# A change to a kernel

A Trainium2 kernel in raw Bass. Each change is traced through the code before it is run; then its result is given, and at the end why.

## The inputs

From the reference program:

~~~python
kernel_name = 'mk_prb_d2_jaxref_r8_e4f409'
~~~

The reference program's inputs, by name, type and shape:

~~~text
L0_attn_x: float32 [16, 512, 128]
L0_attn_Wq: float32 [128, 128]
L0_attn_Wk: float32 [128, 128]
L0_attn_Wv: float32 [128, 128]
L0_attn_Wo: float32 [128, 128]
L0_attn_W_down_kv: float32 [128, 32]
L0_attn_W_up_k: float32 [32, 128]
L0_attn_W_up_v: float32 [32, 128]
L0_ffn_g1: float32 [128]
L0_ffn_w_qkv: float32 [128, 384]
L0_ffn_w_o: float32 [128, 128]
L0_ffn_g2: float32 [128]
L0_ffn_w_router: float32 [128, 8]
L0_ffn_w1: float32 [8, 128, 256]
L0_ffn_w2: float32 [8, 256, 128]
L1_attn_w_qkv: float32 [128, 3072]
L1_attn_w_out: float32 [1024, 128]
L1_attn_ln_g: float32 [128]
L1_attn_ln_b: float32 [128]
L1_attn_mem_beta: float32 [1, 16, 1, 1]
L1_ffn_weight: float32 [128, 128]
L1_ffn_bias: float32 [128]
~~~

## The kernel

This version passes the check below. Parts that the changes do not touch are left out, as marked.

~~~python
from contextlib import ExitStack
import numpy as np
import concourse.bass as bass
from concourse import mybir
F32 = mybir.dt.float32
BF16 = mybir.dt.bfloat16
I32 = mybir.dt.int32
U32 = mybir.dt.uint32
ALU = mybir.AluOpType
ACT = mybir.ActivationFunctionType
AX = mybir.AxisListType
P = 128
NB, S, D = 16, 512, 128
NC = S // P
NT = NB * S // P
H, HD = 16, 8
NG = H // 4
E, TOPK, FF = 8, 2, 256
# ... lines 19 to 34 left out
def fold_weights(nc, c, W):
    with ExitStack() as ctx:
        sb = lambda n, s, d=F32: ctx.enter_context(nc.sbuf_tensor(n, s, d))
        sem = lambda n: ctx.enter_context(nc.semaphore(n))
# ... lines 39 to 94 left out
def front(nc, c, W, nb, K=4):
    with ExitStack() as ctx:
        sb = lambda n, s, d=F32: ctx.enter_context(nc.sbuf_tensor("fr_" + n, s, d))
        sems = []
        def sem(n):
            sems.append(ctx.enter_context(nc.semaphore("fr_" + n)))
# ... lines 101 to 115 left out
        turned, turned_cp, pa, qa_cp, ka_cp, va_cp = (sem(n) for n in "turned turned_cp pa qa_cp ka_cp va_cp".split())
        pb, roped_ps, roped, vb_cp, squared, normsq, nmax = (sem(n) for n in "pb roped_ps roped vb_cp squared normsq nmax".split())
        part1, rest1, part2, part3, stored = (sem(n) for n in "part1 rest1 part2 part3 stored".split())
# ... lines 119 to 126 left out
        with nc.Fori(0, nb // K) as i:
            clear(nc, sems)
            with nc.Block() as block:
                @block.sync
                def _(sp):
                    for k in range(K):
                        sp.dma_start(x[:, k], c["x"][bass.ds(i * K + k, 1)].rearrange("o (c p) d -> p (o c) d", p=P)).then_inc(x_in[k // 2], 16)
                    n = 0
                    for first in range(0, K, 2):
                        two = (first, first + 1)
                        for k in two:
                            sp.wait_ge(normed, k + 1)
                            sp.dma_start(c["xn_d"][bass.ds(i * K + k, 1)].rearrange("o (c p) d -> p (o c) d", p=P), xn[:, k]).then_inc(stored, 16)
                            n += 1
                        for k in two:
                            for a in range(2):
                                sp.wait_ge((va_cp, vb_cp)[a], k + 1)
                                sp.dma_start(c["v_d"][bass.ds((i * K + k) * 2 + a, 1)].rearrange("o p f -> p (o f)"),
                                             v[:, k, a].rearrange("p c f -> p (c f)")).then_inc(stored, 16)
                                n += 1
                        for k in two:
                            for t in range(4):
                                sp.wait_ge(part3, 4 * k + t + 1)
                                dst = c["parts_d"][bass.ds((i * K + k) * 4 + t, 1)].rearrange("o s p f -> p (o s) f")
                                sp.dma_start(dst[:, 0:3], parts[:, k, t]).then_inc(stored, 16)
                                n += 1
                                if t % 2 == 0:
                                    sp.dma_start(dst[:, 3:5], parts[:, k, t, 0:2]).then_inc(stored, 16)
                                    n += 1
                    sp.wait_ge(stored, 16 * n)
                @block.gpsimd
                def _(pool):
                    step = [0]
                    def link(ins):
                        step[0] += 1
                        ins.then_inc(p_step, 1)
                        pool.wait_ge(p_step, step[0])
# ... lines 164 to 196 left out
                def _(pe):
                    def turn(k):
# ... lines 199 to 203 left out
                        for n in range(2):
                            for j in range(NC):
                                ins = pe.transpose(ps[:, B + n, j * P:(j + 1) * P], (xn, hn)[n][:, k, j, :], W["ident"][:])
                            ins.then_inc(turned, 1)
# ... lines 208 to 247 left out
                def _(act):
                    heads = lambda bank: ps[:, bank, :].rearrange("p (c h d) -> p c h d", c=NC, d=HD)
                    values = lambda k, a: v[:, k, a, :, 0:H * (HD + 1)].rearrange("p c (h e) -> p c h e", e=HD + 1)[:, :, :, 0:HD]
                    def take_rows(k):
                        for n in range(2):
                            act.wait_ge(turned, 2 * k + n + 1)
                            act.copy((xnT, hnT)[n][:, k], ps[:, 4 * (k % 2) + n, :]).then_inc(turned_cp, 1)
# ... lines 255 to 262 left out
                    def first_parts(k):
                        act.wait_ge(qa_cp, k + 1)
                        act.copy(parts[:, k, 0, 0], qk[:, k, 0]).then_inc(part1, 1)
                        act.wait_ge(ka_cp, k + 1)
                        act.copy(parts[:, k, 1, 0], qk[:, k, 1]).then_inc(part1, 1)
# ... lines 268 to 271 left out
                        for t in range(2):
                            act.wait_ge(roped, 2 * k + t + 1)
                            act.copy(parts[:, k, 2 + t, 0], qk[:, k, 2 + t]).then_inc(part1, 1)
# ... lines 275 to 286 left out
                def _(dve):
                    step = [0]
                    def link(ins):
                        step[0] += 1
                        ins.then_inc(v_step, 1)
                        dve.wait_ge(v_step, step[0])
# ... lines 293 to 341 left out
def attend(nc, c, W, nb):
    with ExitStack() as ctx:
        sb = lambda n, s, d=F32: ctx.enter_context(nc.sbuf_tensor("at_" + n, s, d))
        sems = []
        def sem(n):
            sems.append(ctx.enter_context(nc.semaphore("at_" + n)))
# ... lines 348 to 370 left out
        stored, v_step, p_step = (sem(n) for n in "stored v_step p_step".split())
# ... lines 372 to 391 left out
        for G, e in enumerate(groups):
# ... lines 393 to 416 left out
        with nc.Fori(0, nb // KB) as i:
            clear(nc, sems)
            with nc.Block() as block:
                @block.sync
                def _(sp):
                    def operand(dst, bb, t, rot, h0, nh, sem_):
# ... lines 423 to 455 left out
                    for a in range(2 * KB):
                        sp.dma_start(v[:, a // 2, a % 2].rearrange("p c f -> p (c f)"),
                                     c["v_d"][bass.ds(i * (2 * KB) + a, 1)].rearrange("o p f -> p (o f)")).then_inc(v_in, 16)
# ... lines 459 to 465 left out
                    for bb in range(KB):
                        for a in range(2):
                            last = max(n for n, j in enumerate(jobs) if j[0] == "OT" and j[2][:2] == ("AT"[a], bb))
                            sp.wait_ge(job_read, last + 1)
                            sp.dma_start(c["on_d"][bass.ds((i * KB + bb) * 2 + a, 1)].rearrange("o p f -> p (o f)"),
                                         on[:, bb, a].rearrange("p c f -> p (c f)")).then_inc(stored, 16)
                    sp.wait_ge(stored, 16 * 2 * KB)
                @block.gpsimd
                def _(pool):
                    step = [0]
                    def link(ins):
                        step[0] += 1
                        ins.then_inc(p_step, 1)
                        pool.wait_ge(p_step, step[0])
# ... lines 480 to 565 left out
                def _(act):
                    for n in range(LAST):
# ... lines 568 to 582 left out
                        for what in (plan[n - 1] if n else []):
                            if what[0] == "PV" and what[3][-1] == NC - 1:
# ... lines 585 to 588 left out
                                act.copy(oT[:, G % 2], ps[:, PV, :]).then_inc(ot_cp, 1)
                @block.vector
                def _(dve):
                    step = [0]
                    def link(ins):
                        step[0] += 1
                        ins.then_inc(v_step, 1)
                        dve.wait_ge(v_step, step[0])
# ... lines 597 to 635 left out
def tail(nc, c, W, nb, K=4):
    with ExitStack() as ctx:
        sb = lambda n, s, d=F32: ctx.enter_context(nc.sbuf_tensor("tl_" + n, s, d))
        sems = []
        def sem(n):
            sems.append(ctx.enter_context(nc.semaphore("tl_" + n)))
# ... lines 642 to 646 left out
        lg, ex, pr = sb("lg", [P, K, NC, E]), sb("ex", [P, K, NC, E]), sb("pr", [P, K, NC, E])
# ... lines 648 to 651 left out
        hdone, logit, lsub, lexp, probd, stored, v_step, p_step = (sem(n) for n in "hdone logit lsub lexp probd stored v_step p_step".split())
        flat = lambda ap: ap.rearrange("p c d -> p (c d)")
        with nc.Fori(0, nb // K) as i:
            clear(nc, sems)
            with nc.Block() as block:
                @block.sync
                def _(sp):
                    seq = lambda t, k: t[bass.ds(i * K + k, 1)].rearrange("o (c p) d -> p (o c) d", p=P)
                    for k in range(K):
                        for a in range(2):
                            sp.dma_start(flat(on[:, k, a]), c["on_d"][bass.ds((i * K + k) * 2 + a, 1)].rearrange("o p f -> p (o f)")).then_inc(loaded[k], 16)
                        sp.dma_start(x[:, k], seq(c["x"], k)).then_inc(loaded[k], 16)
                        sp.dma_start(xn[:, k], seq(c["xn_d"], k)).then_inc(loaded[k], 16)
                    for k in range(K):
                        sp.wait_ge(x1d, k + 1)
                        sp.dma_start(seq(c["x1_d"], k), x1[:, k]).then_inc(stored, 16)
                        sp.wait_ge(hdone, k + 1)
                        sp.dma_start(seq(c["h_d"], k), hs[:, k]).then_inc(stored, 16)
                    for k in range(K):
                        sp.wait_ge(xfd, k + 1)
                        sp.dma_start(seq(c["xf_d"], k), xf[:, k]).then_inc(stored, 16)
                    for k in range(K):
                        sp.wait_ge(probd, k + 1)
                        sp.dma_start(c["pr_d"][:, bass.ds(i * K + k, 1)].rearrange("p o c e -> p (o c) e"), pr[:, k]).then_inc(stored, 16)
                    sp.wait_ge(stored, 64 * K)
# ... lines 677 to 712 left out
                def _(act):
                    for k in range(K):
                        for a in range(2):
                            act.wait_ge(on_t, 2 * k + a + 1)
                            act.copy(onT[:, k, a], ps[:, 2 * k + a, :]).then_inc(on_cp, 1)
                    for k in range(K):
                        act.wait_ge(xft, k + 1)
                        act.copy(xfT[:, k], ps[:, 2 * k, :]).then_inc(xfc, 1)
                    for k in range(K):
                        act.wait_ge(lsub, k + 1)
                        act.activation(ex[:, k], lg[:, k], ACT.Exp).then_inc(lexp, 1)
                @block.vector
                def _(dve):
                    step = [0]
                    def link(ins):
                        step[0] += 1
                        ins.then_inc(v_step, 1)
                        dve.wait_ge(v_step, step[0])
# ... lines 731 to 754 left out
                    for k in range(K):
# ... lines 756 to 758 left out
                        dve.tensor_tensor(pr[:, k], ex[:, k], bc(sc[:, k, 4], E), ALU.mult).then_inc(probd, 1)
def bound_flag(nc, W, nb):
    with ExitStack() as ctx:
        sb = lambda n, s, d=F32: ctx.enter_context(nc.sbuf_tensor("bf_" + n, s, d))
        pb, m, row = sb("pb", [H, nb]), sb("m", [H, 2]), sb("row", [1, 1])
        ps = ctx.enter_context(nc.psum_tensor("bf_ps", [P, 512], F32))
        step, turned = ctx.enter_context(nc.semaphore("bf_step")), ctx.enter_context(nc.semaphore("bf_turned"))
        with nc.Block() as block:
            @block.vector
            def _(dve):
                pairs = W["nmax"][:, 0:2 * nb].rearrange("p (b t) -> p b t", t=2)
                dve.tensor_tensor(pb[:], pairs[:, :, 0], pairs[:, :, 1], ALU.mult).then_inc(step, 1)
                dve.wait_ge(step, 1)
                dve.tensor_reduce(m[:, 0:1], pb[:], AX.X, ALU.max).then_inc(step, 1)
                dve.wait_ge(turned, 1)
                dve.tensor_reduce(row[:], ps[0:1, 0:H], AX.X, ALU.max).then_inc(step, 1)
                dve.wait_ge(step, 3)
                dve.tensor_scalar(row[:], row[:], LIMIT * LIMIT, None, ALU.is_lt).then_inc(step, 1)
                dve.wait_ge(step, 4)
                dve.tensor_scalar(W["flag"][:], row[:], -1.0, 1.0, ALU.mult, ALU.add).then_inc(step, 1)
                dve.wait_ge(step, 5)
            @block.tensor
            def _(pe):
                pe.wait_ge(step, 2)
                pe.transpose(ps[0:1, 0:H], m[:, 0:1], W["ident"][0:H, 0:H]).then_inc(turned, 1)
def attend_any(nc, c, W, nb):
    with ExitStack() as ctx:
        sb = lambda n, s, d=F32: ctx.enter_context(nc.sbuf_tensor("an_" + n, s, d))
        sems = []
        def sem(n):
            sems.append(ctx.enter_context(nc.semaphore("an_" + n)))
# ... lines 790 to 801 left out
        x_in, turned, turned_cp, proj, k_cp, qv_cp, masked = (sem(n) for n in "x_in turned turned_cp proj k_cp qv_cp masked".split())
        scored, clipped, reduced, maxed, exped = (sem(n) for n in "scored clipped reduced maxed exped".split())
        transposed, evacuated, pv, ot_cp, ot_t = (sem(n) for n in "transposed evacuated pv ot_cp ot_t".split())
        zeroed, inverted, weighed, on_t, on_cp, projo, based, added, stored = (
            sem(n) for n in "zeroed inverted weighed on_t on_cp projo based added stored".split())
        S0, TP0, OT, OTT, M0, M1 = 0, 2, 4, 5, 6, 7
        LAST = UNITS + 14
        def wait(eng, s, n):
            if n > 0:
                eng.wait_ge(s, n)
        with nc.Fori(0, nb) as i:
            clear(nc, sems)
            with nc.Block() as block:
                @block.sync
                def _(sp):
# ... lines 817 to 820 left out
                    sp.dma_start(seq(c["h_d"]), hs[:]).then_inc(stored, 16)
                    sp.wait_ge(stored, 16)
# ... lines 823 to 831 left out
                def _(pe):
# ... lines 833 to 835 left out
                    ins.then_inc(turned, 1)
# ... lines 837 to 882 left out
                def _(act):
                    wait(act, turned, 1)
                    act.copy(xnT[:], ps[:, 0, :]).then_inc(turned_cp, 1)
                    wait(act, proj, 1)
                    act.copy(q[:], ps[:, 2, :]).then_inc(qv_cp, 1)
# ... lines 888 to 891 left out
                    for t in range(LAST):
# ... lines 893 to 903 left out
                        if m == 0 and 0 <= g < NG:
                            wait(act, pv, g + 1)
                            wait(act, ot_t, g)
                            act.copy(oT[:], ps[:, OT, :]).then_inc(ot_cp, 1)
                    wait(act, on_t, 1)
                    act.copy(onT[:], ps[:, M0, :]).then_inc(on_cp, 1)
# ... lines 910 to 941 left out
def route(nc, c, W, R):
    with ExitStack() as ctx:
        sb = lambda n, s, d=F32: ctx.enter_context(nc.sbuf_tensor("rt_" + n, s, d))
        sem = lambda n: ctx.enter_context(nc.semaphore(n))
# ... lines 946 to 953 left out
        ones, before = sb("ones", [P, P]), sb("before", [P, P])
        restart = sb("restart", [P, NE])
        cnt, need = sb("cnt", [P, 3, E]), sb("need", [P, E])
        thr, cand, bits, add = sb("thr", [P, E], I32), sb("cand", [P, 3, E], I32), sb("bits", [P, 3, E], I32), sb("add", [P, E], I32)
# ... lines 958 to 967 left out
        s_in, step, counted, scanned = sem("rt_in"), sem("rt_step"), sem("rt_counted"), sem("rt_scanned")
        cnt_ready, bit_step, ranked = sem("rt_cnt_ready"), sem("rt_bit_step"), sem("rt_ranked")
        hot, placed, copied, turned, gated = sem("rt_hot"), sem("rt_placed"), sem("rt_copied"), sem("rt_turned"), sem("rt_gated")
# ... lines 971 to 987 left out
        def _(dve):
            n = [0]
            def link(ins):
                n[0] += 1
                ins.then_inc(step, 1)
                dve.wait_ge(step, n[0])
# ... lines 994 to 1059 left out
            dve.wait_ge(turned, 1)
            link(dve.tensor_copy(R["rows"][0:HALF], ps[0:HALF, 6, 0:64].rearrange("p (m k) -> p m k", k=2)[:, 0:2 * E, :]))
        @block.tensor
        def _(pe):
            pe.wait_ge(step, 1)
# ... lines 1065 to 1067 left out
            for k, marked in enumerate((equal, keep)):
                pe.wait_ge(*((step, 10) if k == 0 else (scanned, 1)))
# ... lines 1070 to 1083 left out
            ins.then_inc(turned, 1)
def experts(nc, c, W, R):
    with ExitStack() as ctx:
        sb = lambda n, s, d=F32: ctx.enter_context(nc.sbuf_tensor("ex_" + n, s, d))
        sem = lambda n: ctx.enter_context(nc.semaphore(n))
# ... lines 1089 to 1095 left out
        turned, turned_cp, hidden, relued, out, scaled, summed = (sem("ex_turned"), sem("ex_turned_cp"), sem("ex_hidden"),
# ... lines 1097 to 1104 left out
        def _(pool):
            for m in range(2 * E):
                pool.indirect_dma_start(xe[0:HALF, m, :], None, c["xf_d"].rearrange("b s d -> (b s) d"),
                                        bass.IndirectOffsetOnAxis(rows[0:HALF, m, 0:1], 0)).then_inc(fetched[m // 2], 16)
                pool.indirect_dma_start(ge[0:HALF, m, :], None, c["gate_d"],
                                        bass.IndirectOffsetOnAxis(rows[0:HALF, m, 1:2], 0)).then_inc(fetched[m // 2], 16)
# ... lines 1111 to 1119 left out
        def _(pe):
            for e in range(E):
# ... lines 1122 to 1127 left out
                ins.then_inc(turned, 1)
# ... lines 1129 to 1144 left out
        def _(act):
            for e in range(E):
                b = e % 2
                act.wait_ge(turned, e + 1)
                act.copy(xeT[:, b], ps[:, b, 0:CAP]).then_inc(turned_cp, 1)
# ... lines 1150 to 1159 left out
B1, SEG, DH = 4, 32, 64
NSEG = S // SEG
PER = 4
BG = NB // B1
PAIRS = H // 2
# ... lines 1165 to 1174 left out
def scale_factors(nc, c, V):
    with ExitStack() as ctx:
        sb = lambda n, s, d=F32: ctx.enter_context(nc.sbuf_tensor("sf_" + n, s, d))
        sem = lambda n: ctx.enter_context(nc.semaphore(n))
# ... lines 1179 to 1193 left out
        step, stat, fact, used = sem("sf_step"), sem("sf_stat"), sem("sf_fact"), sem("sf_used")
        pe_s, act_s, halves = sem("sf_pe"), sem("sf_act"), sem("sf_halves")
        loads = [(V["wqkv"][:], c["w1qkv"]), (V["wout"][:], c["wout"].rearrange("(j p) d -> p j d", p=P)),
                 (V["g"][:], c["ln_g"]), (V["b"][:], c["ln_b"]), (V["bias"][:], c["bias"]), (raw[:], c["beta"]),
                 (V["ident"][:], c["ident"]), (V["cos"][:], c["cos1"]), (V["sin"][:], c["sin1"]), (mask[:], c["mask1"]),
# ... lines 1199 to 1201 left out
        K = NT // NL
# ... lines 1203 to 1212 left out
        def _(pool):
# ... lines 1214 to 1220 left out
            for n in range(NL):
                pool.wait_ge(stat, n + 1)
                pool.tensor_tensor(rstd[:], ve[:], half[:], ALU.pow).then_inc(fact, 1)
# ... lines 1224 to 1236 left out
        def _(dve):
            n_ = [0]
            def link(ins):
                n_[0] += 1
                ins.then_inc(step, 1)
                dve.wait_ge(step, n_[0])
            for n in range(NL):
# ... lines 1244 to 1250 left out
                dve.tensor_scalar(ve[:], mv[:, :, 1], 1e-5, None, ALU.add).then_inc(stat, 1)
# ... lines 1252 to 1254 left out
                dve.wait_ge(fact, n + 1)
# ... lines 1256 to 1282 left out
            link(quantize(dve, link, V["wq"][:], wT[:], V["qs"][:, 1:2], tmp[:], mag[:]))
def scan(nc, c, V, out, nseg):
    with ExitStack() as ctx:
        sb = lambda n, s, d=F32: ctx.enter_context(nc.sbuf_tensor("sc_" + n, s, d))
        sems = []
        def sem(n):
            sems.append(ctx.enter_context(nc.semaphore("sc_" + n)))
            return sems[-1]
        ht, xn, xnn = sb("ht", [P, 2, BG, D]), sb("xn", [P, BG, D]), sb("xnn", [P, BG, D])
        y, hb = sb("y", [P, 2, BG, D]), sb("hb", [P, 2, BG, D])
        st, mv, sc = sb("st", [P, BG, 6]), sb("mv", [P, BG, 2]), sb("sc", [P, 4, BG])
        tq, mq, xq = sb("tq", [P, BG, D]), sb("mq", [P, BG, D]), sb("xq", [P, BG, D], BF16)
        xT, xqT = sb("xT", [P, 2, S]), sb("xqT", [P, 2, S], BF16)
        uu = V["uu"]
        sig = [sb("sq", [P, 4, S]), sb("sk", [P, 4, S])]
# ... lines 1298 to 1304 stand in the diff
        mx, sm = sb("mx", [P, GH]), sb("sm", [P, 4, GH])
        rk, rq = sb("rk", [P, GH]), sb("rq", [P, GH])
# ... lines 1307 to 1313 stand in the diff
        o_seg = out.rearrange("(g f) (s i) d -> f s i g d", f=B1, i=SEG)
        def wait(eng, name, n):
            if n > 0:
                eng.wait_ge(G[name], n)
        flat = lambda ap: ap.rearrange("p g d -> p (g d)")
        by_pos = lambda ap: ap.rearrange("p (n i) -> p n i", i=SEG)
        table = lambda name, q: V[name][:, q].unsqueeze(1).broadcast_to([P, S // SEG, SEG])
        def linker(eng):
            count = [0]
            def link(ins):
                count[0] += 1
                ins.then_inc(G["step"], 1)
                eng.wait_ge(G["step"], count[0])
            return link
        def load(sp, seg, j):
            for f in range(B1):
                sp.dma_start(ht[32 * f:32 * f + 32, j % 2], h_seg[f, bass.ds(seg, 1)].rearrange("o i g d -> (o i) g d")).then_inc(G[f"h_in{j % 2}"], 16)
        def wait_h(eng, j):
            wait(eng, f"h_in{j % 2}", 64 * max(1, (j + 1) // 2))
        def moments(dve, link, j, n, k):
# ... lines 1334 to 1336 left out
            else:
                wait(dve, "xn_d", n)
# ... lines 1339 to 1344 left out
            dve.tensor_scalar(sc[:, 2 * k], mv[:, :, 1], 1e-5, None, ALU.add).then_inc(G["stat"], 1)
        def root(pool, n, k):
            wait(pool, "stat", 2 * (n - 1) + k + 1)
            pool.tensor_tensor(sc[:, 2 * k + 1], sc[:, 2 * k], V["mhalf"][:, 0:BG], ALU.pow).then_inc(G["fact"], 1)
        def normalize(dve, j, n, k):
            dst, src = (xn, xnn)[k], (ht[:, j % 2], xn)[k]
            wait(dve, "fact", 2 * (n - 1) + k + 1)
            wait(dve, "xt", n - 1)
            for g in range(BG):
                ins = dve.tensor_scalar(dst[:, g], src[:, g], mv[:, g, 0:1], sc[:, 2 * k + 1, g:g + 1], ALU.subtract, ALU.mult)
            ins.then_inc(G[("xn_d", "xnn_d")[k]], 1)
        def add_bias(pool, j):
            wait_h(pool, j)
            pool.tensor_tensor(hb[:, j % 2], ht[:, j % 2], V["bias"][:].unsqueeze(1).broadcast_to([P, BG, D]), ALU.add).then_inc(G["hb_d"], 1)
        def round_fp8(dve, link, n):
            wait(dve, "xqt", n - 1)
            quantize(dve, link, flat(xq[:]), flat(xn[:]), V["qs"][:, 0:1], flat(tq[:]), flat(mq[:])).then_inc(G["xq_d"], 1)
        def turn_x(pe, bank, n):
            wait(pe, "xnn_d", n)
            for g in range(BG):
                ins = pe.transpose(ps[:, bank, g * P:(g + 1) * P], xnn[:, g], V["ident"][:])
            ins.then_inc(G["xt"], 1)
        def turn_xq(pe, bank, n):
            wait(pe, "xq_d", n)
            for g in range(BG):
                ins = pe.transpose(ps[:, bank, 0:256].bitcast(BF16)[:, g * P:(g + 1) * P], xq[:, g], V["ident_bf"][:])
            ins.then_inc(G["xqt"], 1)
        def take_x(act, bank, j, n):
            wait(act, "xt", n)
            act.activation(xT[:, j % 2], ps[:, bank, :], ACT.Identity, bias=V["b"][:, 0:1], scale=V["g"][:, 0:1]).then_inc(G["xt_c"], 1)
        def take_xq(act, bank, j, n):
            wait(act, "xqt", n)
            act.copy(xqT[:, j % 2], ps[:, bank, 0:256].bitcast(BF16)).then_inc(G["xqt_c"], 1)
        def prepare(seg):
            with nc.Block() as block:
                @block.sync
                def _(sp):
                    load(sp, seg, 0)
# ... lines 1383 to 1393 left out
                    add_bias(pool, 0)
                @block.tensor
                def _(pe):
                    turn_x(pe, 0, 1)
                    turn_xq(pe, 1, 1)
                @block.scalar
                def _(act):
                    take_x(act, 0, 0, 1)
                    take_xq(act, 1, 0, 1)
        PT = PER * PAIRS
        STEPS = PT + 4
        inside = lambda p: 0 <= p < PT
        starts = range(0, PT, PAIRS)
        def turn(seg, more):
# ... lines 1408 to 1444 stand in the diff
                def _(pool):
                    def features(n):
                        p, which = divmod(n, 2)
                        wait(pool, "mn", n + 1)
# ... lines 1449 to 1463 stand in the diff
                            wait(pool, "pvd", p + 1)
# ... lines 1465 to 1470 stand in the diff
                            o = ol[:, p % 4].rearrange("p g h d -> p (g h d)")
                            pool.tensor_tensor(o, o, t2[:, p % 2].rearrange("p c d -> p (c d)"), ALU.add).then_inc(G["od"], 1)
                        for j in at_step(s, 1):
                            root(pool, j, 0)
                        for j in at_step(s, 3):
                            root(pool, j, 1)
                            wait(pool, "ffn_c", j - 1)
                            add_bias(pool, j)
                @block.tensor
                def _(pe):
                    def project(n):
                        p, which = divmod(n, 2)
                        free_bank(pe, "qk"[which], p)
                        col = 1024 * which + p % PAIRS * P
                        pe.matmul(ps[:, bank_of("qk"[which], p), :], V["wqkv"][:, col:col + P], xT[:, p // PAIRS % 2], start=True, stop=True).then_inc(G["pj"], 1)
                    def values(p):
                        free_bank(pe, "v", p)
                        col = 2048 + p % PAIRS * P
                        for g in range(BG):
                            ins = pe.matmul(ps[:, bank_of("v", p), g * P:(g + 1) * P], xT[:, p // PAIRS % 2, g * P:(g + 1) * P], V["wqkv"][:, col:col + P],
                                            start=True, stop=True)
                        ins.then_inc(G["vp"], 1)
                    def recall(p, which, done):
                        for g in range(BG):
                            for hh in range(2):
                                rows = slice(64 * hh, 64 * hh + 64)
                                for f in range(B1):
                                    at_ = g * P + 32 * f
                                    ins = pe.matmul(ps[32 * f:32 * f + 32, 2 + hh, g * VE:(g + 1) * VE],
                                                    sig[which][rows, p % 4, at_:at_ + 32], V["mem"][rows, p % PAIRS, 4 * g + f, :], start=True, stop=True)
                        ins.then_inc(G[done], 1)
                    def update(p, fs):
                        for f in fs:
                            for g in range(BG):
                                for hh in range(2):
                                    ins = pe.matmul(ps[64 * hh:64 * hh + 64, 4 + f % 2, g * VE:(g + 1) * VE],
                                                    skN[32 * f:32 * f + 32, p % 4, g, 64 * hh:64 * hh + 64],
                                                    uu[32 * f:32 * f + 32, p % PAIRS, g, hh, :], start=True, stop=True)
                        ins.then_inc(G["up"], 1)
                    for s in range(STEPS):
                        if s < PT:
                            if s in starts:
                                wait(pe, "xt_c", s // PAIRS)
# ... lines 1514 to 1516 left out
                        if inside(p):
                            wait(pe, "sg", 2 * p + 2)
                            wait(pe, "v_c", p + 1)
                            wait(pe, "qd", p)
                            wait(pe, "mu", 2 * (p - PAIRS + 1))
                            recall(p, 1, "kr_s")
                            wait(pe, "pt", p + 1)
                            wait(pe, "skc", p + 1)
                            wait(pe, "otc", p - 1)
                            for g in range(BG):
                                for hh in range(2):
                                    for f in range(B1):
                                        ch = 2 * g + hh
                                        ins = pe.matmul(ps[32 * f:32 * f + 32, 6, ch * DH:(ch + 1) * DH], pT[32 * f:32 * f + 32, p % 4, ch, :],
                                                        uu[32 * f:32 * f + 32, p % PAIRS, g, hh, 0:DH], start=True, stop=True)
                            ins.then_inc(G["pvd"], 1)
                        p = s - 1
                        if inside(p):
                            wait(pe, "add_d", 2 * p + 2)
                            wait(pe, "mu", 2 * (s - 3))
                            for hh in range(2):
                                for f in range(B1):
                                    rows = slice(32 * f, 32 * f + 32)
                                    pe.matmul(ps[rows, 4 + hh, 0:BG * SEG], V["ident_bf"][rows, rows], flat(V["mask"][rows]), start=True, stop=False)
                            for hh in range(2):
                                for g in range(BG):
                                    for f in range(B1):
                                        cols = slice(g * P + 32 * f, g * P + 32 * f + 32)
                                        ins = pe.matmul(ps[32 * f:32 * f + 32, 4 + hh, g * SEG:(g + 1) * SEG],
                                                        rot[0][64 * hh:64 * hh + 64, p % 2, cols], rot[1][64 * hh:64 * hh + 64, p % 2, cols],
                                                        start=False, stop=(g == BG - 1))
                            ins.then_inc(G["sS"], 1)
                        if s < PT:
# ... lines 1550 to 1555 left out
                        if inside(p):
                            wait(pe, "sg", 2 * p + 2)
# ... lines 1558 to 1560 left out
                            ins.then_inc(G["skt"], 1)
                        p = s - 3
                        if inside(p):
                            wait(pe, "ud", p + 1)
                            wait(pe, "skc", p + 1)
                            wait(pe, "sx", min(s, PT))
# ... lines 1567 to 1569 left out
                            wait(pe, "skc", min(s, PT))
                            wait(pe, "old", min(p + 2, PT))
# ... lines 1572 to 1576 left out
                        if inside(p):
                            h = p % PAIRS
                            wait(pe, "otc", p + 1)
                            if h == 0:
                                wait(pe, "ydone", p // PAIRS)
                            for g in range(BG):
                                ins = pe.matmul(ps[:, 7, g * P:(g + 1) * P], oT[:, p % 2, g * P:(g + 1) * P], V["wout"][:, h],
                                                start=(h == 0 and g == 0), stop=(h == PAIRS - 1 and g == BG - 1))
# ... lines 1585 to 1589 left out
                        for j in at_step(s, 5):
                            free_bank(pe, "x", j)
                            turn_x(pe, bank_of("x", j), j)
                        for j in at_step(s, 6):
                            free_bank(pe, "xq", j)
                            turn_xq(pe, bank_of("xq", j), j)
                        if s - 7 in starts:
                            j = (s - 7) // PAIRS
                            free_bank(pe, "ffn", j)
                            wait(pe, "xqt_c", j)
                            for g in range(BG):
                                ins = pe.matmul(ps[:, bank_of("ffn", j), g * P:(g + 1) * P], xqT[:, j % 2, g * P:(g + 1) * P], V["wq"][:], start=True, stop=True)
                            ins.then_inc(G["ffn"], 1)
                @block.scalar
                def _(act):
# ... lines 1605 to 1610 stand in the diff
                        wait(act, "ex", n + 1)
                        act.activation(ee[:, n % 2], ee[:, n % 2], ACT.Exp, scale=-1.0).then_inc(G["mn"], 1)
                    for s in range(STEPS):
                        if s < PT:
                            features(2 * s)
                            wait(act, "vp", s + 1)
                            wait(act, "up", 2 * (s - PAIRS + 1))
                            act.copy(uu[:, s % PAIRS, :, :, 0:DH], ps[:, bank_of("v", s), :].rearrange("p (g h d) -> p g h d", h=2, d=DH)).then_inc(G["v_c"], 1)
                            features(2 * s + 1)
                        p = s - 1
                        if inside(p):
                            wait(act, "sx", p + 1)
                            act.activation(ss[:, p % 2], ss[:, p % 2], ACT.Exp).then_inc(G["se"], 1)
                            wait(act, "skt", p + 1)
                            wait(act, "up", 2 * (p - 3))
                            act.copy(skN[:, p % 4].rearrange("p g r -> p (g r)"), ps[:, 6, :]).then_inc(G["skc"], 1)
                        p = s - 3
                        if inside(p):
                            wait(act, "ott", p + 1)
                            wait(act, "oproj", p - 1)
                            act.copy(oT[:, p % 2], ps[:, 6, :]).then_inc(G["otc"], 1)
                        for j in at_step(s, 5):
                            take_x(act, bank_of("x", j), j, j)
                        for j in at_step(s, 6):
                            take_xq(act, bank_of("xq", j), j, j)
                @block.vector
                def _(dve):
                    link = linker(dve)
                    def rope(n):
# ... lines 1640 to 1646 stand in the diff
                    by_head = lambda ap: ap.rearrange("p (g h) d -> p h g d", h=2)
                    head = lambda ap: ap.rearrange("p (h g) -> p h g", h=2)
                    def update(p, k):
                        wait(dve, "up", 2 * p + k + 1)
                        m = V["mem"][:, p % PAIRS].rearrange("p (g f) v -> p f g v", f=B1)[:, 2 * k:2 * k + 2]
                        dve.tensor_tensor(m, m, ps[:, 4:6, 0:BG * VE].rearrange("p b (g v) -> p b g v", g=BG), ALU.add).then_inc(G["mu"], 1)
                    for s in range(STEPS):
                        if s < PT:
                            rope(2 * s)
                        p = s - 2
                        if inside(p):
                            wait(dve, "kr_s", p + 1)
                            link(dve.reciprocal(head(rk[:]), recalled[:, :, :, DH]))
                            wait(dve, "ud", p - 1)
# ... lines 1661 to 1665 left out
                            for hh in range(2):
                                col = 2 * (p % PAIRS) + hh
# ... lines 1668 to 1671 left out
                        if inside(p):
                            wait(dve, "sS", p + 1)
                            link(dve.tensor_reduce(head(mx[:]), scored, AX.X, ALU.max))
                            dve.tensor_tensor(by_head(ss[:, p % 2]), scored, bc(head(mx[:]), SEG), ALU.subtract).then_inc(G["sx"], 1)
                        if s < PT:
                            rope(2 * s + 1)
                        p = s - 2
                        if inside(p):
                            wait(dve, "qr_s", p + 1)
                            col = 2 * (p % PAIRS)
# ... lines 1682 to 1705 left out
                        if s - 7 in starts:
                            j = (s - 7) // PAIRS
                            wait(dve, "ffn", j + 1)
                            wait(dve, "hb_d", j)
                            wait(dve, f"stored{j % 2}", 64 * (j // 2))
                            dve.scalar_tensor_tensor(flat(y[:, j % 2]), ps[:, bank_of("ffn", j), :], V["qs"][:, 4:5], flat(hb[:, j % 2]),
                                                     ALU.mult, ALU.add).then_inc(G["ffn_c"], 1)
                        p = s - 4
                        if inside(p) and p % PAIRS == PAIRS - 1:
                            j = p // PAIRS
                            wait(dve, "oproj", p + 1)
                            wait(dve, "ffn_c", j + 1)
                            dve.tensor_tensor(flat(y[:, j % 2]), flat(y[:, j % 2]), ps[:, 7, :], ALU.add).then_inc(G["ydone"], 1)
        clear(nc, sems)
        prepare(0)
        if nseg > PER:
            with nc.Fori(0, nseg // PER - 1) as i:
                clear(nc, sems)
                turn(i * PER, True)
        clear(nc, sems)
        turn(nseg - PER, False)
def block1_tensors(nc, ctx):
    sb = lambda n, s, d=F32: ctx.enter_context(nc.sbuf_tensor("v_" + n, s, d))
    shapes = dict(wqkv=[P, 3072], wout=[P, PAIRS, D], g=[P, 1], b=[P, 1], bias=[P, D], ibeta=[P, H], rest=[P, H],
                  ident=[P, P], cos=[P, 2, SEG], sin=[P, 2, SEG], qs=[P, 5], mem=[P, PAIRS, NB, VE],
                  uu=[P, PAIRS, BG, 2, VE], mhalf=[P, BG])
    V = {n: sb(n, s) for n, s in shapes.items()}
# ... lines 1733 to 1735 left out
    sb = lambda n, s, d=F32: ctx.enter_context(nc.sbuf_tensor("w_" + n, s, d))
# ... lines 1737 to 1742 left out
def shape_constants():
# ... lines 1744 to 1746 left out
    decay = d.reshape(NC, P, S).transpose(1, 0, 2).copy()
# ... lines 1748 to 1755 left out
    cos, sin = np.cos(ang)[:, feature // 2].T, np.sin(ang)[:, feature // 2].T * sign[:, None]
    rope = np.stack([cos * f32(SCALE_B), sin * f32(SCALE_B), cos, sin], 1).astype(f32)
    seq = np.arange(P)
    low = np.broadcast_to((np.arange(E)[None, :] < np.arange(E)[:, None]).reshape(1, E * E), (P, E * E)).astype(f32)
    restart = np.broadcast_to((np.arange(E * NT) % NT != 0).astype(f32)[None], (P, E * NT)).copy()
    slots = np.broadcast_to((np.arange(E * CAP) % CAP).astype(f32)[None], (P, E * CAP)).copy()
# ... lines 1762 to 1790 left out
def program(nc, c):
# ... lines 1792 to 1805 left out
    with ExitStack() as ctx:
        V = block1_tensors(nc, ctx)
# ... lines 1808 to 1821 left out
~~~

## The check

Each version is built for the chip and then run in the instruction-level simulator with its race detector on. The run must end, and the outputs must be finite and agree with the reference within bounds. A version can fail by a data race, a semaphore race, a deadlock, NaN or inf, wrong values, a read of memory that it has not written, or a refusal by the build. The simulator fills memory that was never written with NaN and refuses most reads of bytes that still belong to an earlier tile.

## Change 1, to the kernel above

~~~diff
--- before.py
+++ after.py
@@ -1298,7 +1298,8 @@
         skN = sb("skN", [P, 4, BG, P])
         ol = sb("ol", [P, 4, BG, 2, DH])
         ee, relu = sb("ee", [P, 2, S]), sb("relu", [P, 2, S])
-        ra, rb = sb("ra", [P, 2, S]), sb("rb", [P, 2, S])
+        ra, rb = sb("ra", [P, 2, S]), sb("rb", [P, S])
+        xs, xw = sb("xs", [P, 2, S]), sb("xw", [P, 2, S])
         rot = [sb("qr", [P, 2, S]), sb("kr", [P, 2, S])]
         GH = 2 * BG
         ss, pT = sb("ss", [P, 2, GH, SEG]), sb("pT", [P, 4, GH, SEG])
@@ -1307,7 +1308,7 @@
         t1, t2 = sb("t1", [P, 2, GH, DH]), sb("t2", [P, 2, GH, DH])
         oT = sb("oT", [P, 2, S])
         ps = ctx.enter_context(nc.psum_tensor("sc_ps", [P, 8, 512], F32))
-        names = ("h_in0 h_in1 stat fact xn_d xnn_d xq_d step xt xt_c xqt xqt_c hb_d ffn ffn_c vp v_c pj ex mn rp sn sg add_d sS skt skc "
+        names = ("h_in0 h_in1 xs_d sw0 sw1 stat fact xn_d xnn_d xq_d step xt xt_c xqt xqt_c hb_d ffn ffn_c vp v_c pj ex mn rp sn sg add_d sS skt skc "
                  "sx se pt pvd old kr_s qr_s kd ud qd od up mu ott otc oproj ydone stored0 stored1").split()
         G = {n: sem(n) for n in names}
         h_seg = c["h_d"].rearrange("(g f) (s i) d -> f s i g d", f=B1, i=SEG)
@@ -1408,37 +1409,48 @@
             readied = {j: PAIRS * (j - 1) for j in range(1, PER + (1 if more else 0))}
             at_step = lambda s, off: [j for j, first in readied.items() if s == first + off]
             users, freed = {}, []
-            def user(key, name, count):
+            def user(key, *counts):
                 users[key] = len(freed)
-                freed.append((name, count))
+                freed.append(counts)
             for s in range(STEPS):
                 if s < PT:
-                    user(("q", s), "rp", 2 * s + 1)
-                    user(("v", s), "v_c", s + 1)
-                    user(("k", s), "rp", 2 * s + 2)
+                    user(("q", s), ("rp", 2 * s + 1), ("ex", 2 * s + 1))
+                    user(("v", s), ("v_c", s + 1))
+                    user(("k", s), ("rp", 2 * s + 2), ("ex", 2 * s + 2))
                 for j in at_step(s, 5):
-                    user(("x", j), "xt_c", j)
+                    user(("x", j), ("xt_c", j))
                 for j in at_step(s, 6):
-                    user(("xq", j), "xqt_c", j)
+                    user(("xq", j), ("xqt_c", j))
                 if s - 7 in starts:
-                    user(("ffn", (s - 7) // PAIRS), "ffn_c", (s - 7) // PAIRS + 1)
+                    user(("ffn", (s - 7) // PAIRS), ("ffn_c", (s - 7) // PAIRS + 1))
             bank_of = lambda *key: users[key] % 2
             def free_bank(pe, *key):
                 if users[key] >= 2:
-                    wait(pe, *freed[users[key] - 2])
+                    for name, count in freed[users[key] - 2]:
+                        wait(pe, name, count)
             with nc.Block() as block:
                 @block.sync
                 def _(sp):
                     for j in sorted(readied)[:2]:
                         load(sp, seg + j, j)
-                    for j in range(PER):
-                        wait(sp, "ydone", j + 1)
-                        for f in range(B1):
-                            sp.dma_start(o_seg[f, bass.ds(seg + j, 1)].rearrange("o i g d -> (o i) g d"), y[32 * f:32 * f + 32, j % 2]).then_inc(G[f"stored{j % 2}"], 16)
-                        if j + 3 in readied:
-                            wait(sp, "xn_d", j + 1)
-                            wait(sp, "hb_d", j + 1)
-                            load(sp, seg + j + 3, j + 3)
+                    def swap(n):
+                        wait(sp, "xs_d", n + 1)
+                        wait(sp, "sn", n - 1)
+                        for odd in range(2):
+                            sp.dma_start(xw[odd:P:2, n % 2], xs[1 - odd:P:2, n % 2]).then_inc(G[f"sw{n % 2}"], 16)
+                    for s in range(STEPS):
+                        if s < PT:
+                            swap(2 * s)
+                            swap(2 * s + 1)
+                        if s >= PAIRS + 3 and s - 3 in range(PAIRS, PT + 1, PAIRS):
+                            j = (s - 3) // PAIRS - 1
+                            wait(sp, "ydone", j + 1)
+                            for f in range(B1):
+                                sp.dma_start(o_seg[f, bass.ds(seg + j, 1)].rearrange("o i g d -> (o i) g d"), y[32 * f:32 * f + 32, j % 2]).then_inc(G[f"stored{j % 2}"], 16)
+                            if j + 3 in readied:
+                                wait(sp, "xn_d", j + 1)
+                                wait(sp, "hb_d", j + 1)
+                                load(sp, seg + j + 3, j + 3)
                     for k in range(2):
                         wait(sp, f"stored{k}", 64 * (PER // 2))
                 @block.gpsimd
@@ -1449,15 +1461,21 @@
                         wait(pool, "qr_s", p - 3)
                         wait(pool, "skt", p - 3)
                         pool.tensor_tensor(sig[which][:, p % 4], ee[:, n % 2], relu[:, n % 2], ALU.add).then_inc(G["sg"], 1)
+                    def turned(n):
+                        p, which = divmod(n, 2)
+                        wait(pool, f"sw{n % 2}", 32 * (p + 1))
+                        wait(pool, "add_d", n)
+                        pool.tensor_tensor(by_pos(rb[:]), by_pos(xw[:, n % 2]), table("sin", which), ALU.mult).then_inc(G["sn"], 1)
+                        wait(pool, "sn", n + 1)
                         wait(pool, "rp", n + 1)
-                        pool.tensor_tensor(by_pos(rb[:, n % 2]), by_pos(rb[:, n % 2]), table("sin", which), ALU.mult).then_inc(G["sn"], 1)
-                        wait(pool, "sn", n + 1)
                         wait(pool, "sS", p - 1)
-                        pool.tensor_tensor(rot[which][:, p % 2], ra[:, n % 2], rb[:, n % 2], ALU.add).then_inc(G["add_d"], 1)
+                        pool.tensor_tensor(rot[which][:, p % 2], ra[:, n % 2], rb[:], ALU.add).then_inc(G["add_d"], 1)
                     for s in range(STEPS):
                         p = s - 2
                         if s < PT:
                             features(2 * s)
+                        if 0 < s <= PT:
+                            turned(2 * s - 1)
                         if inside(p):
                             new = uu[:, p % PAIRS, :, :, 0:DH]
                             wait(pool, "kd", p + 1)
@@ -1465,6 +1483,7 @@
                             pool.tensor_tensor(new, new, t1[:, p % 2].rearrange("p (g h) d -> p g h d", h=2), ALU.subtract).then_inc(G["ud"], 1)
                         if s < PT:
                             features(2 * s + 1)
+                            turned(2 * s)
                         if inside(p):
                             wait(pool, "qd", p + 1)
                             wait(pool, "old", p + 1)
@@ -1605,6 +1624,8 @@
                     def features(n):
                         x = ps[:, bank_of("qk"[n % 2], n // 2), :]
                         wait(act, "pj", n + 1)
+                        wait(act, f"sw{n % 2}", 32 * (n // 2))
+                        act.copy(xs[:, n % 2], x).then_inc(G["xs_d"], 1)
                         wait(act, "sg", n - 1)
                         act.activation(ee[:, n % 2], x, ACT.Relu, scale=-1.0)
                         act.activation(relu[:, n % 2], x, ACT.Relu).then_inc(G["ex"], 1)
@@ -1640,7 +1661,6 @@
                         x = ps[:, bank_of("qk"[n % 2], n // 2), :]
                         wait(dve, "ex", n + 1)
                         wait(dve, "add_d", n - 1)
-                        dve.stream_shuffle(rb[:, n % 2], x, [lane ^ 1 for lane in range(32)])
                         dve.tensor_tensor(by_pos(ra[:, n % 2]), by_pos(x), table("cos", n % 2), ALU.mult).then_inc(G["rp"], 1)
                     recalled = ps[:, 2:4, 0:BG * VE].rearrange("p h (g v) -> p h g v", v=VE)
                     scored = ps[:, 4:6, 0:BG * SEG].rearrange("p h (g j) -> p h g j", j=SEG)
~~~

### Trace

1. The hunks, in order.
- Buffers: `rb` shrinks from `[P, 2, S]` to `[P, S]`. `xs` and `xw`, each `[P, 2, S]` fp32, are new.
- Semaphores `xs_d`, `sw0` and `sw1` join `names`.
- - `user`/`free_bank`: each bank user can now record several (name, count) pairs. The q and k users record `rp` and `ex`.
- SP: `swap(n)` issues two DMAs from `xs` to `xw` on interleaved partitions. The output stores and loads move into an `s` loop.
- Pool: `features` loses its rotary half. A new `turned(n)` is called for 2s-1 and 2s.
- ACT: `features` gains a copy of the PSUM bank into `xs`.
- DVE: `rope` loses `stream_shuffle`.

2. Space. `xs` and `xw` add 2 * 2 * 512 * 4 = 8192 bytes per partition and `rb` returns 2048, so the growth is 6144. The printed large tensors of `scan` come to roughly 105 KiB. From `V`, `wqkv` takes 12 KiB, `wout` 4 KiB, and `mem` and `uu` with VE near 65 take about 49 KiB. Together this is roughly 170 KiB against the 208 KiB usable figure of the Trainium skill's SBUF page. VE and the tensors of `V` beyond the printed ones are left out, so the sum is not exact, but it is not near the limit.

3. Operand legality. `xw[odd:P:2, n % 2]` and `xs[1 - odd:P:2, n % 2]` are both 64 partitions by 512 elements, fp32 on both sides, issued from SP. The partition step of 2 stands in the leading dimension, and the later dimension is a contiguous run inside a row. The Trainium skill's DMA page warns only of later dimensions that step partitions, so that warning does not apply. For odd=0, partitions 0, 2, ..., 126 receive 1, 3, ..., 127. For odd=1, partitions 1, 3, ..., 127 receive 0, 2, ..., 126. Together they give lane ^ 1, which is what the removed shuffle did. The Pool instructions read `xw`, the sin table, `ra` and `rb`, all in SBUF. The ACT copy reads PSUM and writes SBUF, which that engine may do.

4. Who writes `xw` and `rb` before their first read? For n=0, ACT copies into `xs[:, 0]` and raises `xs_d` to 1. `swap(0)` waits for 1, skips `sn` at -1, and its two DMAs raise `sw0` to 32. `turned(0)` waits `sw0 >= 32`, writes all of `rb`, raises `sn` to 1, waits for 1, and reads `rb`. Both partition halves are covered.

5. Can `sw0` reach a threshold from mixed DMAs? The skill warns about two DMAs in flight that share a semaphore. Here both DMAs of `swap(0)` must finish before 32 is reached. `swap(2)` needs `xs_d >= 3`, and ACT performs that copy only after `wait(act, "sw0", 32)`. So `swap(2)` cannot contribute early. A middle trip, n=21: ACT waits `sw1 >= 320`, the total after swaps 1 to 19. Pool waits 352, which needs `swap(21)` complete. The last, n=63: Pool waits 1024. No threshold is met by a partial group.

6. Reuse of the slots.
- `xs[:, n % 2]` is overwritten after `sw` shows `swap(n-2)` done.
- `xw[:, n % 2]` is overwritten after `wait(sp, "sn", n - 1)`. The multiply of `turned(n-2)` is what raises `sn` to n-1, so its read is over.
- `rb` has one slot. `turned(n)` waits `add_d >= n` before the multiply, and that is the add of `turned(n-1)`.
- `ra[:, n % 2]` is rewritten by `rope(n)` after `add_d >= n - 1`, the add of `turned(n-2)`.
- `rot` keeps the wait `sS >= p - 1`.
Each reuse has its own wait.

7. PSUM. Does the new ACT copy meet DVE or PE in the same bank? The copy comes before the two Relu activations on ACT, and `ex` is raised by the second. The skill gives ACT a strict FIFO queue. DVE waits `ex >= n + 1` before it reads the bank. PE waits both `rp` and `ex` of the bank's last user. With users q, v, k at indices 3s, 3s+1 and 3s+2, q(s) and k(s) share a bank, and k(s) waits `rp >= 2s+1` and `ex >= 2s+1`. The v copy uses the other bank. The extra users at offsets 5, 6 and 7 are stored as tuples of one pair, and the loop in `free_bank` unpacks them.

8. Does the later `turned(2s-1)` close a cycle? PE at step s waits `add_d >= 2s` before the scores. Pool at step s first runs `features(2s)`, which needs `mn >= 2s+1` from ACT, which needs `pj >= 2s+1`. That `project(2s)` must precede the scores on PE. The `if s < PT` block at the top of the PE loop precedes the scores, but its call lines are left out. ACT's order, `features(2s)`, then `vp`, then `features(2s+1)`, fits a projection at the top and the second one in the later `if s < PT` block.

`turned(2s-1)` then needs `swap(2s-1)` and `rp >= 2s`. Both follow from step s-1: ACT raised `xs_d` to 2s there, SP's `sn >= 2s-2` comes from `turned(2s-3)` in Pool step s-1, and `rope(2s-1)` ran at the end of DVE step s-1.

9. The rest of the ring at s=6.
- `rope(12)` needs `add_d >= 11`, which `turned(10)` gave in Pool step 5.
- `turned(11)` lets PE compute the scores of p=5, so DVE gets `sS >= 6`.
- `rope(13)` needs `add_d >= 12`, given by `turned(11)`.
- Pool's `ud` needs `kd >= 5`, which DVE reaches after PE's recall. That recall stands before PE's `add_d` wait.
- ACT `features(13)` needs `sw1 >= 192`, so `swap(11)`, already issued in SP step 5.
- `turned(12)` needs `swap(12)` and `rp >= 13`. `swap(12)` needs `sn >= 11`, from `turned(10)`.
Every edge goes to an earlier step, or to an earlier place in the same step.

10. SP order with the stores. The stores come at s = 11, 19, 27 and 35. At s=11 SP has issued swaps up to 23 and waits `ydone >= 1`, which DVE raises at the end of its step 11 for p=7. Work up to that point needs swaps up to 22, and Pool needs `swap(23)` only in step 12. So blocking `swap(24)` does not hold up `ydone`. The load of j=3 then waits `xn_d >= 1` and `hb_d >= 1`, both from j=1 near step 3, and is needed near step 16. With `more`, the load of j=4 is issued at s=19 and needed near 24. DVE wants `stored0 >= 64` at s=23, and that store was issued at 11. `stored1 >= 64` at s=31 comes from s=19. No late load or store blocks its own producer.

11. The ends. At s=0 Pool runs only `turned(0)`. At s=32 the condition `0 < s <= PT` runs `turned(63)`, so PE at s=32 finds `add_d >= 64`. STEPS is 36, so SP reaches s=35 and stores j=3. Pool has waited for every swap, so none is in flight when the Block ends. The three new semaphores are created by `sem(n)`, which puts them in `sems`, so `clear` resets them.

12. Values. `xs` is a plain fp32 copy, and the product with sin and the add with `ra` are unchanged in form. The removed shuffle had no semaphore of its own; `rp` is still raised by the cos product.

13. Weighing. The riskiest new access is the DMA write of `xw`, against Pool's read of the old tile and the DMA's own read of `xs`. It closes by `wait(sp, "sn", n - 1)` and `wait(act, f"sw{n % 2}", 32 * (n // 2))`. Some doubt remains over the left-out PE lines and over the two unordered DMAs whose partitions interleave, although these are disjoint. No fault follows from the printed lines, so the version is expected to pass.

Verdict before the run: it passes the check (chance of passing: 83 in 100).

### Result

The version passed the check. It also gave the right result on a Trainium2 chip.

## Why change 1 passed

A near version failed with a data race:

~~~text
PsumBankConflict: PSUM bank conflict (core 0): Activation READ(sc_ps) and the earlier DVE READ(sc_ps) both use PSUM bank 0, partitions 0-31, and nothing orders them: the earlier instruction is DVE instruction #4195 and engine Activation is only synchronized with DVE instructions through #4194.
Prior Instruction I-15901 : DVE TensorTensor wait:S[sc_pj]>=1 out=[dt.float32@sc_ra_set:[[1024, 128], [1, 512]]] in=[dt.float32@sc_ps_set:[[4096, 128], [1, 512]], dt.float32@v_cos_set:[[64, 128], [0, 16], [1, 32]]] op=AluOpType.mult  update:S[sc_rp]++1
[cut]
~~~

From that version to this one:

~~~diff
--- before.py
+++ after.py
@@ -1660,5 +1660,5 @@
                     def rope(n):
                         x = ps[:, bank_of("qk"[n % 2], n // 2), :]
-                        wait(dve, "pj", n + 1)
+                        wait(dve, "ex", n + 1)
                         wait(dve, "add_d", n - 1)
                         dve.tensor_tensor(by_pos(ra[:, n % 2]), by_pos(x), table("cos", n % 2), ALU.mult).then_inc(G["rp"], 1)
~~~

The place most easily broken is the PSUM bank of each q or k projection, which ACT and DVE both read. The change adds `act.copy(xs[:, n % 2], x)` ahead of the two Relu activations. The DVE cos product then reads the same `x`. The Trainium skill's PSUM page counts two engines reading one bank and quadrant at once as a collision, reads against reads included.

The order comes from `wait(dve, "ex", n + 1)` in `rope`. `ex` is raised by the second Relu, the last of ACT's three reads of the bank, and ACT is a strict FIFO.

The near version waits `pj` instead, which shows only that the matmul is done. Its message names an Activation read and DVE instruction #4195, a TensorTensor waiting `S[sc_pj]>=1`, both on bank 0, partitions 0-31, with nothing ordering them. The wait value 1 and the update of `sc_rp` fit `rope(0)`; the ACT side is likely one of the three reads in `features(0)`, as its instruction is cut.

The bank's next matmul is held by the pairs ("rp", ...) and ("ex", ...) that `free_bank` now waits for. The swap itself is kept by `wait(sp, "sn", n - 1)` and by ACT's wait on `sw0`/`sw1`. The rule is from the skill and the message.

The trace in hindsight. Step 7 decided it: it asked whether the new ACT copy meets DVE in a bank and closed it with the `ex` wait, the very line the near version lacks. Recounted: `sw1 >= 320` at n=21 is swaps 1 to 19, ten swaps of 32; 352 and 1024 also hold. Two details are off, and neither changes a conclusion. In step 7 the indices 3s, 3s+1 and 3s+2 hold only through s=5, since the x user added at s=5 and the later extra users shift them; q, v and k stay consecutive, so q(s) and k(s) still share a bank. In step 8 `rope(2s-1)` does not stand at the end of DVE step s-1, since the `qr_s` part and the `ffn` and `ydone` parts follow it there. Step 8 rested on left-out PE lines for the place of the projections, and step 2 on an unprinted VE and partly unseen tensors. The result settles both doubts for the simulator's check, along with the interleaved DMAs; the chip run was reported right as well. Step 13 ranked the `xw` write as the riskiest access, which no run shows; the near run points at step 7's bank.

To carry over. When a change adds a read of a PSUM bank on one engine, check that it is ordered against every other engine's read of that bank and quadrant, as by a wait that covers the earlier read, and that the two do not merely both wait on the matmul that filled it.
